# A change to a kernel

A Trainium2 kernel in raw Bass. Each change is traced through the code before it is run; then its result is given, and at the end why.

## The reference

~~~python
import numpy as np
import jax
import jax.numpy as jnp
def _softmax(x, axis=-1):
    return jax.nn.softmax(x, axis=axis)
def _gelu(x):
    return jax.nn.gelu(x, approximate=True)
def _silu(x):
    return jax.nn.silu(x)
def _sigmoid(x):
    return jax.nn.sigmoid(x)
def _layernorm(x, axis=-1, eps=1e-05):
    m = jnp.mean(x, axis=axis, keepdims=True)
    v = jnp.var(x, axis=axis, keepdims=True)
    return (x - m) / jnp.sqrt(v + eps)
def _scatter_add(tgt, idx, src, axis=0):
    return tgt.at[idx].add(src)
def _segment_sum(src, seg, n):
    return jax.ops.segment_sum(src, seg, n)
kernel_name = 'mk_adj_ffn_d1_adj_r2_8df035'
def setup_inputs(seed: int=0):
    np.random.seed(seed)
    _w = jnp.asarray
    def _rec_inputs():
        import jax
        import jax.numpy as jnp
        _gk = jax.random.key(seed)
        x = 4.136e-05 + 0.9999 * jax.random.normal(jax.random.fold_in(_gk, 1), (4096, 256), jnp.float32)
        _a = jax.random.bernoulli(jax.random.fold_in(_gk, 2), 0.000488281, (4096, 4096))
        _a = jnp.logical_or(_a, jnp.swapaxes(_a, -1, -2))
        _a = jnp.logical_or(_a, jnp.eye(4096, dtype=bool))
        _af = _a.astype(jnp.float32)
        adj = _af
        return (x, adj)
    x, adj = _rec_inputs()
    def _L0_gnn_setup():
        import jax, jax.numpy as jnp
        import numpy as np
        N = 8192
        D_IN = 256
        D_OUT = 256
        AVG_DEG = 32.0
        key = jax.random.key(seed)
        k1, k2, k3, k4 = jax.random.split(key, 4)
        p = AVG_DEG / N
        adjacency = (jax.random.uniform(k1, (N, N)) < p).astype(jnp.float32)
        adjacency = jnp.maximum(adjacency, adjacency.T)
        node_degree = jnp.sum(adjacency, axis=1, keepdims=True) + 1.0
        x = jax.random.normal(k2, (N, D_IN), dtype=jnp.float32)
        W = jax.random.normal(k3, (D_IN, D_OUT), dtype=jnp.float32) * (1.0 / np.sqrt(D_IN))
        b = jax.random.normal(k4, (D_OUT,), dtype=jnp.float32) * 0.01
        return {'x': x, 'adjacency': adjacency, 'node_degree': node_degree, 'W': W, 'b': b}
    _L0_gnn_all = _L0_gnn_setup()
    _L0_gnn_in = {k: v for k, v in _L0_gnn_all.items() if k in ('W', 'b')}
    del _L0_gnn_all
    def _L0_ffn_setup():
        import jax, jax.numpy as jnp
        import numpy as np
        IN_DIM = 256
        HID = 512
        E = 16
        TOPK = 2
        key = jax.random.key(seed)
        ks = jax.random.split(key, 8)
        s = 0.02
        x = jax.random.normal(ks[0], (4, 1024, IN_DIM), dtype=jnp.float32)
        Wr = jax.random.normal(ks[1], (IN_DIM, E), dtype=jnp.float32) * s
        br = jnp.zeros((E,), dtype=jnp.float32)
        W1 = jax.random.normal(ks[2], (E, IN_DIM, HID), dtype=jnp.float32) * s
        b1 = jnp.zeros((E, HID), dtype=jnp.float32)
        W2 = jax.random.normal(ks[3], (E, HID, IN_DIM), dtype=jnp.float32) * s
        b2 = jnp.zeros((E, IN_DIM), dtype=jnp.float32)
        return {'x': x, 'Wr': Wr, 'br': br, 'W1': W1, 'b1': b1, 'W2': W2, 'b2': b2}
    _L0_ffn_all = _L0_ffn_setup()
    _L0_ffn_in = {k: v for k, v in _L0_ffn_all.items() if k in ('Wr', 'br', 'W1', 'b1', 'W2', 'b2')}
    del _L0_ffn_all
    return {'x': x, 'adj': adj, 'L0_gnn_W': _L0_gnn_in['W'], 'L0_gnn_b': _L0_gnn_in['b'], 'L0_ffn_Wr': _L0_ffn_in['Wr'], 'L0_ffn_br': _L0_ffn_in['br'], 'L0_ffn_W1': _L0_ffn_in['W1'], 'L0_ffn_b1': _L0_ffn_in['b1'], 'L0_ffn_W2': _L0_ffn_in['W2'], 'L0_ffn_b2': _L0_ffn_in['b2']}
def reference(x, adj, L0_gnn_W, L0_gnn_b, L0_ffn_Wr, L0_ffn_br, L0_ffn_W1, L0_ffn_b1, L0_ffn_W2, L0_ffn_b2):
    import jax
    import jax.numpy as jnp
    def _L0_gnn_ref(x, adjacency, node_degree, W, b):
        import jax, jax.numpy as jnp
        import numpy as np
        N = 8192
        D_IN = 256
        D_OUT = 256
        AVG_DEG = 32.0
        n = adjacency.shape[0]
        a_hat = adjacency + jnp.eye(n, dtype=adjacency.dtype)
        dinv = jax.lax.rsqrt(node_degree)
        a_norm = dinv * a_hat * dinv
        pooled = a_norm @ x + x
        return jax.nn.relu(pooled @ W + b)
    def _L0_ffn_ref(x, Wr, br, W1, b1, W2, b2):
        import jax, jax.numpy as jnp
        import numpy as np
        IN_DIM = 256
        HID = 512
        E = 16
        TOPK = 2
        token_shape = x.shape[:-1]
        xf = x.reshape(-1, x.shape[-1])
        T = xf.shape[0]
        logits = xf @ Wr + br
        probs = jax.nn.softmax(logits, axis=-1)
        topk_w, topk_idx = jax.lax.top_k(probs, TOPK)
        topk_w = topk_w / jnp.maximum(topk_w.sum(-1, keepdims=True), 1e-09)
        combine = jnp.zeros((T, E), dtype=xf.dtype).at[jnp.arange(T)[:, None], topk_idx].add(topk_w)
        y = jnp.zeros_like(xf)
        for e in range(E):
            h = jax.nn.gelu(xf @ W1[e] + b1[e], approximate=False)
            o = h @ W2[e] + b2[e]
            y = y + combine[:, e:e + 1] * o
        y = xf + y
        return y.reshape(*token_shape, IN_DIM)
    deg = jnp.maximum((adj != 0).astype(jnp.float32).sum(-1), 1.0)
    x = x + _L0_gnn_ref(_layernorm(x, axis=-1), adj, deg[..., None], L0_gnn_W, L0_gnn_b)
    x = x + _L0_ffn_ref(_layernorm(x, axis=-1)[None], L0_ffn_Wr, L0_ffn_br, L0_ffn_W1, L0_ffn_b1, L0_ffn_W2, L0_ffn_b2)[0]
    return x
_drawn_inputs = setup_inputs
def setup_inputs(seed=0):
    import zlib
    import numpy as np
    out = dict(_drawn_inputs(seed))
    spreads = {'L0_ffn_br': (0.0, 0.287), 'L0_ffn_b1': (0.0, 0.8), 'L0_ffn_b2': (0.0, 0.272)}
    factors = {'L0_gnn_b': 8.0}
    for name, (base, spread) in spreads.items():
        noise = np.random.default_rng([zlib.crc32(name.encode()), seed]).standard_normal(out[name].shape)
        drawn = base * np.exp(spread * noise) if base else spread * noise
        out[name] = jnp.asarray(drawn.astype(out[name].dtype))
    for name, factor in factors.items():
        out[name] = (out[name] * factor).astype(out[name].dtype)
    return out
~~~

## The kernel

This version passes the check below. Parts that the changes do not touch are left out, as marked.

~~~python
from contextlib import ExitStack
import numpy as np
import concourse.bass as bass
from concourse import mybir
ALU = mybir.AluOpType
ACT = mybir.ActivationFunctionType
AX_X = mybir.AxisListType.X
F32 = mybir.dt.float32
F16 = mybir.dt.float16
I32 = mybir.dt.int32
U32 = mybir.dt.uint32
P = 128
N = 4096
D = 256
E = 16
H = 512
TOPK = 2
T = N // P
DC = D // P
HC = H // P
CH = 4
CW = N // CH
JC = CW // P
AB = 4
DEPTH = 2
LAG = 6
XR = 4
SG = 2.0 ** 8
QUEUE = ((0, 1), (2, 3))
PADS = ((0, 4), (4, 8), (8, 16))
TURN = 2
Q = 4
PQ = P // Q
RUN = 4
WE = 2 * (DC * H + HC * D)
EARLY = E // 2
G = 2 * CH
GRAPH = 4
XC = CH
XT = T // XC
HW = D + 2
EPS = 1e-5
CAP = N
BLOCKS = N * TOPK // P + E - 1
U = 8
ROUNDS = (BLOCKS + U - 1) // U
LATE = 4
ROOM = CAP + P
PLACES = E * ROOM + P
RW = 272
SX = 2.0 ** 11
SY = 2.0 ** 9
SW = 2.0 ** 8
SH = 2.0 ** 6
def build(nc, x, adj, gnn_W, gnn_b, Wr, br, W1, b1, W2, b2, out):
    ctx = ExitStack()
    def sb(name, shape, dt):
        return ctx.enter_context(nc.sbuf_tensor(name, shape, dt))
    def sem(name):
        return ctx.enter_context(nc.semaphore(name))
    rows = nc.dram_tensor("rows", (PLACES, RW), F32, kind="Internal").ap()
# ... lines 62 to 66 left out
    yh, yl = yparts[:, :, 0:HW], yparts[:, :, HW:HW + D]
    def w_at(e, which, part):
        return e * WE + (2 * which + part) * DC * H
    abuf = sb("abuf", [P, AB * Q * CW], F16)
    arrived = abuf[:, :].rearrange("p (k a w) -> p k a w", k=AB, a=Q)
    b1all = abuf[:, :].bitcast(F32)
# ... lines 73 to 86 left out
    pad = sb("pad", [P, RW], F32)
# ... lines 88 to 101 left out
    before = sb("before", [P, P], F16)
# ... lines 103 to 109 left out
    xf_twice = [xf[:, k, :].unsqueeze(1).broadcast_to([P, TOPK, D]) for k in range(2)]
# ... lines 111 to 114 left out
    dif8 = sb("dif8", [P, XT], F32)
    minus = sb("minus", [P, T], F32)
    shift0 = sb("shift0", [P, T], F32)
    pooled = sb("pooled", [P, D], F32)
    x1 = orows[:, 0, :]
    xfT = orows[:, 1, :]
    parts = [feat[:, k, :, 0:D].bitcast(F16).rearrange("p k (v d) -> p v k d", v=2) for k in range(2)]
    rowinfo = feat[:, :, :, D:D + 2]
    pad_at = sb("pad_at", [1, E], I32)
    warm = sb("warm", [P, 1], F32)
    base = [orows[:, 7 - k, :] for k in range(2)]
    deg = sb("deg", [P, 2], F32)
    bst = sb("bst", [P, 6], F32)
    mv = sb("mv", [P, 2], F32)
    vr = sb("vr", [P, 2], F32)
    bs = sb("bs", [P, 2], F32)
    lg = sb("lg", [P, E], F32)
    ex2 = sb("ex2", [P, 1], F32)
    p8 = sb("p8", [P, 8], F32)
# ... lines 134 to 153 left out
    banks = [ctx.enter_context(nc.psum_tensor(f"bank{i}", [P, 512], F32)) for i in range(8)]
    ps_P = banks[0]
# ... lines 156 to 164 left out
    S = {}
    def ev(name):
        if name not in S:
            S[name] = sem(name)
        return S[name]
    def after(eng, name, t):
        eng.wait_ge(ev(name), t + 1)
    def passed(eng):
        eng.sem_inc(ev("passed"), 1)
    CONSTANTS = 14
    base_out = [sem(f"base_out{k}") for k in range(2)]
    x_in = [sem(f"x_in{c}") for c in range(XC)]
    a_in = [sem(f"a_in{k}") for k in range(AB)]
    w_in = [sem(f"w_in{k}") for k in range(2)]
    w_late = [sem(f"w_late{k}") for k in range(2)]
    listed = [sem(f"listed{c}") for c in range(2)]
    padded = [sem(f"padded{k}") for k in range(len(PADS))]
    xg_in = [sem(f"xg_in{c}") for c in range(U)]
    added = [sem(f"added{k}") for k in range(2)]
    def after_added(eng, q, r):
        n = q * (U // 2) + r // 2
        eng.wait_ge(added[r % 2], (n + 1) * 16)
    def landed(eng, sems, q, r):
        eng.wait_ge(sems[r], (q + 1) * 16)
# ... lines 189 to 191 left out
    def load_adj(eng, i, k, b):
        eng.dma_start(arrived[b * PQ:(b + 1) * PQ, k % AB, :, :],
                      adj_v[bass.ds(pair(i, k), 1), k % 2, b, :, :, :].rearrange("n i a c -> i (n a) c"))\
           .then_inc(a_in[k % AB], 16)
    def load_x(eng, c, b):
        eng.dma_start(xin[b * PQ:(b + 1) * PQ, c * XT:(c + 1) * XT, :].rearrange("p (n h) d -> p n (h d)", h=2),
                      x_v[b][:, c * XT // 2:(c + 1) * XT // 2, :]).then_inc(x_in[c], 16)
# ... lines 199 to 202 left out
    def tile(i, k):
        return i * RUN + k
    def pair(i, k):
        return i * (RUN // 2) + k // 2
    def chunk(k, c, ahead):
        return k + (c + ahead) // CH, (c + ahead) % CH
    def over_tiles(eng, step):
        for k in range(RUN):
            step(0, k)
        with eng.Fori(1, T // RUN - 1) as i:
            for k in range(RUN):
                step(i, k)
        for k in range(RUN + DEPTH):
            step(T // RUN - 1, k)
    def is_(t, cond):
        return cond(t) if isinstance(t, int) else True
    def over_blocks(eng, step):
        for q in range(LATE):
            for r in range(U):
                step(q, r)
        with eng.Fori(LATE, ROUNDS - 1) as q:
            for r in range(U):
                step(q, r)
        for r in range(BLOCKS + 2 - U * (ROUNDS - 1)):
            step(ROUNDS - 1, r)
    def late(q, r):
        return (U * q + r) // 2 if isinstance(q, int) and r % 2 and U * q + r < 4 * (E - EARLY) else None
    def w_dram(e, which):
        return (W1, W2)[which][bass.ds(e, 1), :, :].rearrange("a (c p) n -> p (a c) n", p=P)
    def staged(slot, which):
        return wst[:, slot, :].rearrange("p (c n) -> p c n", c=(DC, HC)[which])
    def shift(q, r, k):
        return q + (r + k) // U, (r + k) % U
    def exists(q, r):
        return not isinstance(q, int) or 0 <= U * q + r < BLOCKS
    def blk(q, r):
        return q * U + r
    def fixed(q):
        return isinstance(q, int) and q == 0
    def is_block(at, q, r):
        return isinstance(at[0], int) and at == (q, r)
    def in_table(q, r):
        return blk(q, r) - U
    def write_pads(eng, which):
        eng.wait_ge(ev("counted_out"), 1)
        for e in range(*PADS[which]):
            at_place = eng.value_load(pad_at[0:1, e:e + 1], min_val=e * ROOM, max_val=e * ROOM + CAP)
            eng.dma_start(rows[bass.ds(at_place, P), :], pad[:, :]).then_inc(padded[which], 16)
    def after_pads(eng, which):
        first, end = PADS[which]
        eng.wait_ge(padded[which], 16 * (end - first))
    block = ctx.enter_context(nc.Block())
    @block.sync
    def _(sp):
        for b in QUEUE[0]:
            load_x(sp, 0, b)
        sp.dma_start(wg_arrival, gnn_W.rearrange("(c p) n -> p c n", p=P)).then_inc(ev("w_gnn_in"), 16)
        for b in QUEUE[0]:
            load_x(sp, 1, b)
        for dst, src in consts:
            sp.dma_start(dst, src).then_inc(ev("consts_in"), 16)
        for c in (2, 3):
            for b in QUEUE[0] + QUEUE[1]:
                load_x(sp, c, b)
        def store_base(i, k):
            after(sp, "base_made", tile(i, k))
            sp.dma_start(out_v[bass.ds(pair(i, k), 1), k % 2, :, :, :].rearrange("n a i d -> (n a) i d"), base[k % 2])\
              .then_inc(base_out[k % 2], 16)
        def load_b1():
            sp.wait_ge(ev("at_made"), T * CH)
            b1_v = b1.rearrange("(c e) h -> c (e h)", c=CH).unsqueeze(1)
            n = E * H // CH
            for c in range(CH):
                sp.dma_start(b1all[:, c * n:(c + 1) * n], b1_v[c].broadcast_to([P, n])).then_inc(ev("b1_in"), 16)
        def step(i, k):
            t = tile(i, k)
            if is_(t, lambda t: 2 <= t < T + 2):
                store_base(i, k - 2)
            if isinstance(t, int) and t == T:
                load_b1()
            if isinstance(t, int) and t == 0:
                sp.wait_ge(ev("b2_cut"), 1)
                after(sp, "b2_zeros", 0)
                sp.dma_start(b2hl[E:2 * E, :], b2l).then_inc(ev("b2_in"), 16)
            if k % 2 == 0 and is_(t, lambda t: t < T):
                which = k // 2
                if is_(i, lambda i: i >= 1):
                    sp.wait_ge(ev("w_cut"), i * 2 + which - 1)
                sp.dma_start(staged(which, which), w_dram(i, which)).then_inc(w_in[which], 16)
        over_tiles(sp, step)
        def load_block(q, r):
            if not isinstance(q, int) or q > 0:
                after_added(sp, q - 1, r)
            if fixed(q):
                row = r * ROOM
            else:
                passed(sp)
                row = sp.value_load(tab[0:1, bass.ds(in_table(q, r), 1)], min_val=0, max_val=PLACES - P)
            sp.dma_start(xg[r], rows[bass.ds(row, P), :]).then_inc(xg_in[r], 16)
        def load_late(j):
            sp.wait_ge(ev("w_cut"), 2 * EARLY + (j - 1 if j >= 2 else 0))
            sp.dma_start(staged(j % 2, j % 2), w_dram(EARLY + j // 2, j % 2)).then_inc(w_late[j % 2], 16)
        AHEAD = 4
        def bstep(q, r):
            if late(q, r) is not None and late(q, r) + 2 < 2 * (E - EARLY):
                load_late(late(q, r) + 2)
            nxt = shift(q, r, AHEAD)
            if is_block(nxt, 0, PADS[1][0]):
                after_pads(sp, 1)
            if is_block(nxt, 1, 0):
                after(sp, "table_made", 0)
                sp.wait_ge(ev("spare_pads"), 16)
                after_pads(sp, 2)
            if exists(*nxt):
                load_block(*nxt)
        load_late(0)
        load_late(1)
        write_pads(sp, 0)
        for odd in (0, 1):
            sp.wait_ge(listed[odd], 16 * TOPK * T // 2)
        sp.wait_ge(ev("multiplied"), T * CH)
        after_pads(sp, 0)
        for r in range(AHEAD):
            load_block(0, r)
        over_blocks(sp, bstep)
        for b in (BLOCKS - 2, BLOCKS - 1):
            after_added(sp, *divmod(b, U))
    @block.tensor
    def _(pe):
        def own_product(t):
            if is_(t, lambda t: t >= 1):
                after(pe, "own_copied", t - 1)
            pe.matmul(ps_Z[:, 0:D], gb_ones[:, :], gbm[:, :], start=True, stop=False)
            high, low = own_parts(t)
            pe.matmul(ps_Z[:, 0:D], id16[:, :], high, start=False, stop=False)
            pe.matmul(ps_Z[:, 0:D], id16[:, :], low, start=False, stop=True).then_inc(ev("own_made"), 1)
        def xf_T(s, odd):
            after(pe, "xf_made", s)
            if is_(s, lambda s: s >= 1):
                after(pe, "xf_T_copied", s - 1)
            for c in range(DC):
                mm = pe.transpose(ps_X[:, c * P:(c + 1) * P], xf[:, odd, c * P:(c + 1) * P], id32[:, :])
            mm.then_inc(ev("xf_T"), 1)
        def logits(r):
            after(pe, "xf_T_copied", r)
            if is_(r, lambda r: r >= 1):
                after(pe, "lg_made", r - 1)
            for c in range(DC):
                mm = pe.matmul(ps_S[:, 0:E], xfT[:, c * P:(c + 1) * P], wr[:, c, :], start=c == 0, stop=c == DC - 1)
            mm.then_inc(ev("logits"), 1)
        def rank(v, odd):
            after(pe, "mask_made", v)
            pe.matmul(ps_P[:, 0:E], before[:, :], msk[:, odd, :], start=False, stop=True, skip_group_check=True)\
              .then_inc(ev("ranked"), 1)
        def count(v, odd):
            after(pe, "place_read", v)
            pe.matmul(ps_P[:, 0:E], rest[:, :], msk[:, odd, :], start=False, stop=True, skip_group_check=True)\
              .then_inc(ev("counted"), 1)
        def own_parts(t):
            return [part.rearrange("p n d -> p (n d)")
                    for part in (yh[:, bass.ds(t, 1), 0:D], yl[:, bass.ds(t, 1), :])]
        def own_rows(t, odd):
            for part in own_parts(t):
                pe.matmul(ps_acc[odd][:, 0:D], id16[:, :], part, start=False, stop=False)
# ... lines 367 to 378 left out
        def x_T(n):
            after(pe, "x_normed", n)
            if n >= 2:
                after(pe, "x_T_copied", n - 2)
            for c in range(DC):
                mm = pe.transpose(ps_xT[n % 2][:, c * P:(c + 1) * P], xn[:, n % XR, c * P:(c + 1) * P], id32[:, :])
            mm.then_inc(ev("x_T"), 1)
# ... lines 386 to 410 left out
        def step(i, k):
            t, odd = tile(i, k), k % 2
            s, r = t - 1, t - 2
            has_t = is_(t, lambda t: 1 <= t < T)
            has_s = is_(s, lambda s: 0 <= s < T)
            has_r = is_(r, lambda r: 0 <= r < T)
            for g in range(G):
                c, half = divmod(g, 2)
                if has_t and not half:
                    pe.wait_ge(ev("at_made"), t * CH + c + 1)
                    if c == 0 and is_(t, lambda t: t >= 2):
                        after(pe, "pooled", t - 2)
                if has_t:
                    for j in range(g * JC // 2, (g + 1) * JC // 2):
                        neighbours(odd, j)
                if g == 0 and has_t:
                    own_rows(t, odd)
                    own_product(t)
                if g == 4 and has_r:
                    rank(r, odd)
                if g == 5 and has_s:
                    xf_T(s, 1 - odd)
                if g == 6 and has_r:
                    count(r, odd)
                if g == 7 and has_s:
                    logits(s)
        pe.wait_ge(ev("constants"), CONSTANTS)
        pe.wait_ge(ev("w_gnn_in"), 16)
        pe.matmul(ps_P[:, 0:E], ones16[:, :], firsts[:, :], start=True, stop=True)
        first_tile()
        over_tiles(pe, step)
        def tokens_T(q, r):
            landed(pe, xg_in, q, r)
            for c in range(2 * DC):
                mm = pe.transpose(q_x[r % 2][:, c * P:(c + 1) * P], xg16[r][:, c * P:(c + 1) * P], id16[:, :])
            mm.then_inc(ev("tokens_T"), 1)
        expert = {}
        def expert_of(q, r):
            if fixed(q):
                return r
            return pe.value_load(tab[0:1, bass.ds(in_table(q, r) + P, 1)], min_val=0, max_val=E - 1)
# ... lines 452 to 463 left out
                    n += 1
            mm.then_inc(ev("hidden"), 1)
        def hidden_T(q, r):
            after(pe, "gelued", blk(q, r))
            for c in range(HC):
                mm = pe.transpose(q_g[r % 2][:, c * P:(c + 1) * P], hg[r % 2][:, c * P:(c + 1) * P], id32[:, :])
            mm.then_inc(ev("hidden_T"), 1)
        def expert_out(q, r):
            e = expert[r] if r < U - 2 else expert_of(q, r)
            after(pe, "low_cut", blk(q, r))
            if not isinstance(q, int) or blk(q, r) >= 2:
                after(pe, "weighted", blk(q, r) - 2)
            n = 0
            pe.matmul(q_o[r % 2][:, 0:D], sel[:, bass.ds(e, 1)].broadcast_to([P, P]), b2hl[:, :], start=True, stop=False)
            for c in range(HC):
                high, low = hh[:, r % 2, c * P:(c + 1) * P], hl[:, r % 2, c * P:(c + 1) * P]
                wh = wall[:, bass.ds(w_at(e, 1, 0) + c * D, D)]
                wl = wall[:, bass.ds(w_at(e, 1, 1) + c * D, D)]
                for a, w in ((high, wh), (high, wl), (low, wh)):
                    mm = pe.matmul(q_o[r % 2][:, 0:D], a, w, start=False, stop=n == 3 * HC - 1)
                    n += 1
            mm.then_inc(ev("expert_out"), 1)
        pe.wait_ge(ev("table_step"), 14)
        for k, c in enumerate((3, 4)):
            mm = pe.matmul(ps_R[0:1, k * P:(k + 1) * P], tbl[:, c:c + 1], id32[:, :], start=True, stop=True)
        mm.then_inc(ev("table_T"), 1)
        after(pe, "earlier_ready", 0)
        pe.matmul(ps_S[0:1, 0:P], tbl[:, 5:6], id32[:, :], start=True, stop=True).then_inc(ev("earlier_T"), 1)
        after(pe, "table_made", 0)
        after(pe, "earlier_made", 0)
        pe.wait_ge(ev("b2_in"), 16)
        pe.wait_ge(ev("sel_made"), 3)
        tokens_T(0, 0)
        def bstep(q, r):
            prev, prev2, nxt = shift(q, r, -1), shift(q, r, -2), shift(q, r, 1)
            if exists(q, r):
                hidden(q, r)
            if exists(*nxt):
                tokens_T(*nxt)
# ... lines 503 to 508 left out
    def _(act):
        def cut_high_weights(i, which):
            act.wait_ge(w_in[which], i * 16 + 16)
            n = DC * H
            act.activation(wall[:, bass.ds(w_at(i, which, 0), n)], wst[:, which, :], ACT.Copy, scale=SW)\
               .then_inc(ev("w_high"), 1)
        def copy_xf_T(r):
            after(act, "xf_T", r)
            if is_(r, lambda r: r >= 1):
                after(act, "logits", r - 1)
            act.activation(xfT, ps_X[:, 0:D], ACT.Copy).then_inc(ev("xf_T_copied"), 1)
        def copy_own(t):
            after(act, "own_made", t)
            if is_(t, lambda t: t >= 1):
                after(act, "pooled", t - 1)
            act.activation(qs, ps_Z[:, 0:D], ACT.Copy, scale=1.0 / SY).then_inc(ev("own_copied"), 1)
        def high_part(i, k):
            r = tile(i, k)
            after(act, "xf_made", r)
            if is_(r, lambda r: r >= 2):
                act.wait_ge(listed[k % 2], pair(i, k) * 16 * TOPK)
            act.activation(parts[k % 2][:, 0, :, :], xf_twice[k % 2], ACT.Copy)\
               .then_inc(ev("high_made"), 1)
        def place_numbers(i, k):
            r = tile(i, k)
            after(act, "place_sum", r)
            if is_(r, lambda r: r >= 2):
                act.wait_ge(listed[k % 2], pair(i, k) * 16 * TOPK)
            act.activation(posi[:, k % 2, :], posf[:, :], ACT.Copy).then_inc(ev("placed"), 1)
# ... lines 538 to 546 left out
        def exps(v):
            after(act, "top_l", v)
            if is_(v, lambda v: v >= 1):
                after(act, "weight_put", v - 1)
            act.activation(ex2[:, :], p8[:, 0:1], ACT.Exp, scale=-1.0, bias=p8[:, 1:2]).then_inc(ev("exps_made"), 1)
        def normalize(n):
            if n % XT == 0:
                after(act, "x_shift", n // XT)
            if n >= XR:
                after(act, "x_T", n - XR)
            act.activation(xn[:, n % XR, :], xin[:, n, :], ACT.Identity, scale=rstd[:, n:n + 1], bias=shift0[:, n:n + 1])\
               .then_inc(ev("x_normed"), 1)
        def copy_x_T(n):
            after(act, "x_T", n)
            if n >= 2:
                after(act, "y_made", n - 2)
            act.activation(xnT[:, n % 2, :], ps_xT[n % 2][:, 0:D], ACT.Copy).then_inc(ev("x_T_copied"), 1)
        def high_y(n):
            after(act, "y_made", n)
            act.activation(yh[:, n, 0:D], ps_Y[n % 2][:, 0:D], ACT.Copy, scale=SY).then_inc(ev("y_high"), 1)
# ... lines 567 to 569 left out
        for n in range(T + 2):
# ... lines 571 to 576 left out
            if n == 2:
                act.wait_ge(ev("consts_in"), 16 * len(consts))
                act.activation(gbm[:, :], gb, ACT.Copy, scale=SG).then_inc(ev("gb_high"), 1)
        after(act, "b2_zeros", 0)
        act.activation(b2hl[0:E, :], b2s, ACT.Copy, scale=SW).then_inc(ev("b2_high"), 1)
        def step(i, k):
            t = tile(i, k)
            s, r = t - 1, t - 2
            has_s = is_(s, lambda s: 0 <= s < T)
            has_r = is_(r, lambda r: 0 <= r < T)
            if has_r:
                high_part(i, k - 2)
                exps(r)
            if is_(t, lambda t: t < T):
                copy_own(t)
            if has_s:
                make_base(i, k - 1)
            if has_r:
                place_numbers(i, k - 2)
            if has_s:
                copy_xf_T(s)
            if k % 2 == 1 and is_(t, lambda t: t < T):
                cut_high_weights(i, k // 2)
        over_tiles(act, step)
        act.activation(warm[:, :], mhalf[:, 0:1], ACT.Gelu).then_inc(ev("gelu_warm"), 1)
        write_pads(act, 1)
        write_pads(act, 2)
        after(act, "x1_made", T - 1)
        act.wait_ge(ev("multiplied"), T * CH)
        def cut_high_late(j):
            act.wait_ge(w_late[j % 2], j // 2 * 16 + 16)
            n = DC * H
            a = w_at(EARLY + j // 2, j % 2, 0)
            act.activation(wall[:, a:a + n], wst[:, j % 2, :], ACT.Copy, scale=SW).then_inc(ev("w_high"), 1)
        def gelu(q, r):
            after(act, "biased", blk(q, r))
            act.activation(hg[r % 2], hg[r % 2], ACT.Gelu).then_inc(ev("gelued"), 1)
        def cut_high(q, r):
            after(act, "hidden_T", blk(q, r))
            if not isinstance(q, int) or blk(q, r) >= 2:
                after(act, "expert_out", blk(q, r) - 2)
            act.activation(hh[:, r % 2, :], q_g[r % 2][:, :], ACT.Copy, scale=SH).then_inc(ev("high_cut"), 1)
# ... lines 619 to 628 left out
    def _(dve):
        V = dve
        def stats_of(c, k):
            if k == 0:
                V.wait_ge(x_in[c], 16 * Q)
            V.bn_stats(st6[:, c, k, :], xin[:, c * XT + k, :]).then_inc(ev("bn"), 1)
        def stats(c):
# ... lines 636 to 638 left out
            V.tensor_tensor(mean[:, c * XT:(c + 1) * XT], m_e, m_o, ALU.add).then_inc(ev("mean_sum"), 1)
            V.tensor_tensor(dif8[:, :], m_e, m_o, ALU.subtract).then_inc(ev("dif"), 1)
            V.tensor_tensor(var8[:, c, :], v_e, v_o, ALU.add).then_inc(ev("var_sum"), 1)
            after(V, "mean_sum", c)
# ... lines 643 to 657 left out
        def transpose_chunk(i, k, c):
            n = tile(i, k) * CH + c
            V.wait_ge(a_in[k % AB], (tile(i, k) - k % AB) * (16 * Q // AB) + 16 * Q)
            if is_(n, lambda n: n >= CH):
                V.wait_ge(ev("multiplied"), n - CH + 1)
            V.transpose(at[:, c, :].bitcast(I32).rearrange("p (n a i) -> p a n i", a=Q, i=PQ),
                        arrived[:, k % AB, :, c * CW // CH:(c + 1) * CW // CH].bitcast(I32)
                        .rearrange("p a (n q) -> p a n q", q=PQ))\
             .then_inc(ev("at_made"), 1)
        def low_y(n):
            after(V, "y_high", n)
            V.scalar_tensor_tensor(out=yl[:, n, :], in0=ps_Y[n % 2][:, 0:D], scalar=SY, in1=yh[:, n, 0:D],
                                   op0=ALU.mult, op1=ALU.subtract).then_inc(ev("y_low"), 1)
# ... lines 671 to 690 left out
        V.scalar_tensor_tensor(out=b2l, in0=b2s, scalar=SW, in1=b2hl[0:E, :],
                               op0=ALU.mult, op1=ALU.subtract).then_inc(ev("b2_cut"), 1)
        def degree(s, odd):
            V.wait_ge(ev("multiplied"), s * CH + CH)
            V.tensor_scalar(deg[:, 0:1], ps_acc[odd][:, D:D + 1], 1.0, SY, ALU.max, ALU.mult).then_inc(ev("degree"), 1)
        def one_over_degree(s):
            after(V, "degree", s)
            V.reciprocal(deg[:, 1:2], deg[:, 0:1]).then_inc(ev("dinv"), 1)
        def pool_y(s, odd):
            after(V, "own_copied", s)
            after(V, "dinv", s)
            V.scalar_tensor_tensor(out=pooled[:, :], in0=ps_acc[odd][:, 0:D], scalar=deg[:, 1:2], in1=qs,
                                   op0=ALU.mult, op1=ALU.add).then_inc(ev("pooled"), 1)
        def residual(s):
            after(V, "pooled", s)
            if is_(s, lambda s: s >= 1):
                after(V, "base_made", s - 1)
            V.scalar_tensor_tensor(out=x1, in0=pooled[:, :], scalar=0.0,
                                   in1=xin[:, bass.ds(s, 1), :].rearrange("p n d -> p (n d)"),
                                   op0=ALU.max, op1=ALU.add).then_inc(ev("x1_made"), 1)
        def x1_stats(s):
            after(V, "x1_made", s)
            V.bn_stats(bst[:, :], x1).then_inc(ev("x1_stats"), 1)
        def x1_aggr(s):
            after(V, "x1_stats", s)
            passed(V)
            V.bn_aggr(mv[:, :], bst[:, :]).then_inc(ev("x1_aggr"), 1)
        def x1_var(s):
            after(V, "x1_aggr", s)
            V.tensor_scalar(vr[:, 0:1], mv[:, 1:2], EPS, SX ** -2, ALU.add, ALU.mult).then_inc(ev("x1_var"), 1)
        def cut_low_weights(i, which):
            after(V, "w_high", i * 2 + which)
            n = DC * H
            V.scalar_tensor_tensor(out=wall[:, bass.ds(w_at(i, which, 1), n)], in0=wst[:, which, :], scalar=SW,
                                   in1=wall[:, bass.ds(w_at(i, which, 0), n)],
                                   op0=ALU.mult, op1=ALU.subtract).then_inc(ev("w_cut"), 1)
# ... lines 727 to 737 left out
        def add_router_bias(r):
            after(V, "logits", r)
            V.scalar_tensor_tensor(out=lg[:, :], in0=ps_S[:, 0:E], scalar=1.0 / SX, in1=brb[:, :],
                                   op0=ALU.mult, op1=ALU.add).then_inc(ev("lg_made"), 1)
        def top_values(r):
            after(V, "lg_made", r)
            if is_(r, lambda r: r >= 1):
                after(V, "exps_made", r - 1)
            passed(V)
            V.max(p8[:, :], lg[:, :]).then_inc(ev("top_l"), 1)
        def top_indices(r):
            after(V, "top_l", r)
            passed(V)
            V.max_index(i8[:, :], p8[:, :], lg[:, :]).then_inc(ev("top_i"), 1)
        def index_numbers(r):
            after(V, "top_i", r)
            V.tensor_copy(i2[:, :], i8[:, 0:2]).then_inc(ev("top_if"), 1)
        def one_hots(r, odd):
            after(V, "top_if", r)
            V.tensor_tensor(oh[:, odd, :, :], iota_e[:, :].unsqueeze(1).broadcast_to([P, 2, E]),
                            i2[:, :].unsqueeze(2).broadcast_to([P, 2, E]), ALU.is_equal).then_inc(ev("hot"), 1)
        def mask(r, odd):
            after(V, "hot", r)
            if is_(r, lambda r: r >= 2):
                after(V, "counted", r - 2)
            V.tensor_tensor(msk[:, odd, :], oh[:, odd, 0, :], oh[:, odd, 1, :], ALU.add).then_inc(ev("mask_made"), 1)
        def put_places(i, j):
            v, odd = tile(i, j), j % 2
            after(V, "ranked", v)
            V.tensor_tensor(junk[:, :, :], oh[:, odd, :, :], ps_P[:, 0:E].unsqueeze(1).broadcast_to([P, 2, E]), ALU.mult)\
             .then_inc(ev("place_read"), 1)
            after(V, "exps_made", v)
            V.tensor_scalar(sc[:, 0:1], ex2[:, :], 1.0, 1e-9, ALU.add, ALU.max).then_inc(ev("top_sum"), 1)
            after(V, "place_read", v)
            if is_(v, lambda v: v >= 2):
                V.wait_ge(listed[odd], pair(i, j) * 16 * TOPK)
            if is_(v, lambda v: v >= 1):
                after(V, "placed", v - 1)
            V.tensor_reduce(posf[:, :], junk[:, :, :], AX_X, ALU.add).then_inc(ev("place_sum"), 1)
            after(V, "top_sum", v)
            V.reciprocal(sc[:, 1:2], sc[:, 0:1]).then_inc(ev("top_inv"), 1)
            V.tensor_copy(rowinfo[:, odd, :, 0].bitcast(I32), ids[:, bass.ds(v, 1)].broadcast_to([P, TOPK]))\
             .then_inc(ev("rows_put"), 1)
            after(V, "top_inv", v)
            V.tensor_scalar(rowinfo[:, odd, 0, 1:2], sc[:, 1:2], 1.0 / (SH * SW), None, ALU.mult)\
             .then_inc(ev("weight0_put"), 1)
            V.tensor_scalar(rowinfo[:, odd, 1, 1:2], ex2[:, :], sc[:, 1:2], 1.0 / (SH * SW), ALU.mult, ALU.mult)\
             .then_inc(ev("weight_put"), 1)
        V.wait_ge(ev("constants"), CONSTANTS)
        V.wait_ge(ev("consts_in"), 16 * len(consts))
        V.tensor_scalar(odd_p[:, :], iota_p[:, :], 0.5, -0.25, ALU.mult, ALU.add).then_inc(ev("odd_step"), 1)
        after(V, "odd_step", 0)
        V.tensor_scalar(odd_p[:, :], odd_p[:, :], 2.0 ** 23, None, ALU.add).then_inc(ev("odd_step"), 1)
        after(V, "odd_step", 1)
        V.tensor_scalar(odd_p[:, :], odd_p[:, :], 2.0 ** 23, -2.0, ALU.subtract, ALU.mult).then_inc(ev("odd_step"), 1)
        after(V, "odd_step", 2)
        V.tensor_scalar(odd_p[:, :], odd_p[:, :], iota_p[:, 0:1], None, ALU.add).then_inc(ev("odd_step"), 1)
        def step(i, k):
            t, odd = tile(i, k), k % 2
            s, r = t - 1, t - 2
            has_s = is_(s, lambda s: 0 <= s < T)
            has_r = is_(r, lambda r: 0 <= r < T)
            def turn(j):
                k2, c2 = chunk(k, j, TURN)
                if is_(tile(i, k2), lambda t2: 1 <= t2 < T):
                    transpose_chunk(i, k2, c2)
            if has_s:
                degree(s, 1 - odd)
            if has_r:
                add_router_bias(r)
            if has_s:
                one_over_degree(s)
            if has_r:
                top_values(r)
            if has_s:
                pool_y(s, 1 - odd)
            if has_r:
                top_indices(r)
            if has_s:
                residual(s)
            if has_r:
                index_numbers(r)
            if has_s:
                x1_stats(s)
            if has_r:
                one_hots(r, odd)
            if has_s:
                x1_aggr(s)
            if has_r:
                mask(r, odd)
            if has_s:
                x1_var(s)
            turn(0)
            if has_s:
                norm_x1(s, 1 - odd)
            turn(1)
            if has_r:
                put_places(i, k - 2)
            turn(2)
            turn(3)
            if k % 2 == 1 and is_(t, lambda t: t < T):
                cut_low_weights(i, k // 2)
        over_tiles(V, step)
        after(V, "counted", T - 1)
        V.tensor_copy(pad_at[:, :], ps_P[0:1, 0:E]).then_inc(ev("counted_out"), 1)
        V.tensor_copy(run[:, :], ps_P[:, 0:E]).then_inc(ev("run_copied"), 1)
        after(V, "run_copied", 0)
        V.tensor_scalar(cnt[:, :], run[:, :], P / 2 - 0.5, 1.0 / P, ALU.add, ALU.mult).then_inc(ev("table_step"), 1)
        V.wait_ge(ev("table_step"), 1)
        V.tensor_scalar(cnt[:, :], cnt[:, :], 2.0 ** 23, None, ALU.add).then_inc(ev("table_step"), 1)
        V.wait_ge(ev("table_step"), 2)
        V.scalar_tensor_tensor(out=nblk[:, :], in0=cnt[:, :], scalar=2.0 ** 23, in1=first_block[:, :],
                               op0=ALU.subtract, op1=ALU.subtract).then_inc(ev("table_step"), 1)
        V.wait_ge(ev("table_step"), 3)
        V.tensor_scalar(nblk[:, :], nblk[:, :], 0.0, None, ALU.max).then_inc(ev("table_step"), 1)
        V.wait_ge(ev("table_step"), 4)
        V.wait_ge(ev("w_cut"), 2 * EARLY)
# ... lines 855 to 864 left out
        V.tensor_tensor_reduce(out=junk[:, 0, :], in0=cum[:, :], in1=nblk[:, :], scale=1.0, scalar=0.0,
                               op0=ALU.mult, op1=ALU.add, accum_out=tbl[:, 1:2]).then_inc(ev("table_step"), 1)
# ... lines 867 to 873 left out
        V.scalar_tensor_tensor(out=tbl[:, 3:4], in0=tbl[:, 0:1], scalar=float(ROOM), in1=tbl[:, 2:3],
                               op0=ALU.mult, op1=ALU.add).then_inc(ev("table_step"), 1)
# ... lines 876 to 879 left out
        V.tensor_copy(tab[:, :], ps_R[0:1, 0:2 * P]).then_inc(ev("table_made"), 1)
# ... lines 881 to 893 left out
        V.tensor_copy(earlier[:, :], ps_S[0:1, 0:P]).then_inc(ev("earlier_made"), 1)
# ... lines 895 to 898 left out
        def copy_tokens_T(q, r):
            after(V, "tokens_T", blk(q, r))
            if not isinstance(q, int) or blk(q, r) >= 2:
                after(V, "hidden", blk(q, r) - 2)
            V.tensor_copy(xgT[:, r % 2, :], q_x[r % 2][:, 0:2 * D]).then_inc(ev("tokens_T_copied"), 1)
        def expert_of(q, r):
            if fixed(q):
                return r
            return V.value_load(tab[0:1, bass.ds(in_table(q, r) + P, 1)], min_val=0, max_val=E - 1)
        def bias1(q, r, e):
            after(V, "hidden", blk(q, r))
            if not isinstance(q, int) or blk(q, r) >= 2:
                after(V, "hidden_T", blk(q, r) - 2)
            V.scalar_tensor_tensor(out=hg[r % 2], in0=q_h[r % 2][:, :], scalar=1.0 / (SX * SW),
                                   in1=b1all[:, bass.ds(e * H, H)],
                                   op0=ALU.mult, op1=ALU.add).then_inc(ev("biased"), 1)
        def cut_low(q, r):
            after(V, "high_cut", blk(q, r))
            V.scalar_tensor_tensor(out=hl[:, r % 2, :], in0=q_g[r % 2][:, :], scalar=SH, in1=hh[:, r % 2, :],
                                   op0=ALU.mult, op1=ALU.subtract).then_inc(ev("low_cut"), 1)
        def weigh(q, r):
            after(V, "expert_out", blk(q, r))
            if not isinstance(q, int) or q > 0:
                after_added(V, q - 1, r)
            V.tensor_scalar(orow[r], q_o[r % 2][:, 0:D], info[r][:, 1:2].bitcast(F32), None, ALU.mult)\
             .then_inc(ev("weighted"), 1)
        def cut_low_late(j):
            after(V, "w_high", 2 * EARLY + j)
            n = DC * H
            a, b = w_at(EARLY + j // 2, j % 2, 0), w_at(EARLY + j // 2, j % 2, 1)
            V.scalar_tensor_tensor(out=wall[:, b:b + n], in0=wst[:, j % 2, :], scalar=SW, in1=wall[:, a:a + n],
                                   op0=ALU.mult, op1=ALU.subtract).then_inc(ev("w_cut"), 1)
# ... lines 931 to 947 left out
    def _(pool):
        L = pool
# ... lines 950 to 954 left out
        L.affine_select(out=id32[:, :], in_=id32[:, :], compare_op=ALU.not_equal, fill=1.0, base=0,
                        pattern=[[-1, P]], channel_multiplier=1).then_inc(ev("p_id32"), 1)
        L.wait_ge(ev("p_id32"), 2)
        L.tensor_copy(id16[:, :], id32[:, :]).then_inc(ev("constants"), 1)
        L.wait_ge(ev("p_ones16"), 1)
        L.affine_select(out=before[:, :], in_=ones16[:, :], compare_op=ALU.is_gt, fill=0.0, base=0,
                        pattern=[[1, P]], channel_multiplier=-1).then_inc(ev("constants"), 1)
        L.iota(iota_e[:, :], [[1, E]], base=0, channel_multiplier=0, allow_small_or_imprecise_dtypes=True)\
         .then_inc(ev("constants"), 1)
        L.iota(iota_p[:, :], [[0, 1]], base=0, channel_multiplier=1, allow_small_or_imprecise_dtypes=True)\
         .then_inc(ev("constants"), 1)
        for a in range(Q):
            L.wait_ge(ev("constants"), 4 + a)
            L.iota(ids[a * PQ:(a + 1) * PQ, :], [[2 * PQ, T // 2], [1, 2]], base=a * CW, channel_multiplier=2)\
             .then_inc(ev("constants"), 1)
        L.wait_ge(ev("constants"), 4 + Q)
        L.affine_select(out=rest[:, :], in_=ones16[:, :], compare_op=ALU.is_ge, fill=0.0, base=0,
                        pattern=[[-1, P]], channel_multiplier=1).then_inc(ev("constants"), 1)
        L.iota(run[:, :], [[ROOM, E]], base=0, channel_multiplier=0, allow_small_or_imprecise_dtypes=True)\
         .then_inc(ev("p_run"), 1)
        after(L, "p_run", 0)
        L.affine_select(out=run[:, :], in_=run[:, :], compare_op=ALU.is_ge, fill=0.0, base=0,
                        pattern=[[0, E]], channel_multiplier=-1).then_inc(ev("p_run"), 1)
        after(L, "p_run", 1)
        L.tensor_copy(firsts[:, :], run[:, :]).then_inc(ev("constants"), 1)
        for half in (0, 1):
            L.iota(first_block[:, half * EARLY:E - EARLY + half * EARLY], [[ROOM // P, EARLY]],
                   base=half * EARLY * ROOM // P + 1 - half, channel_multiplier=0,
                   allow_small_or_imprecise_dtypes=True).then_inc(ev("constants"), 1)
        L.memset(mhalf[:, :], -0.5).then_inc(ev("constants"), 1)
        L.memset(pad[:, :], 0.0).then_inc(ev("pad_zero"), 1)
        L.memset(feat[:, :, :, D:RW], 0.0).then_inc(ev("constants"), 1)
        after(L, "pad_zero", 0)
        L.iota(pad[:, D:D + 1].bitcast(I32), [[0, 1]], base=N, channel_multiplier=1).then_inc(ev("pad_made"), 1)
        L.memset(sel[:, :], 0.0).then_inc(ev("sel_made"), 1)
        for k in range(2):
            L.wait_ge(ev("sel_made"), 1 + k)
            L.affine_select(out=sel[:, :], in_=sel[:, :], compare_op=ALU.not_equal, fill=SH, base=-E * k,
                            pattern=[[-1, E]], channel_multiplier=1).then_inc(ev("sel_made"), 1)
        def rstd0(c):
            after(L, "var_ready", c)
# ... lines 996 to 1008 left out
        after(L, "pad_made", 0)
        L.dma_start(rows[E * ROOM:PLACES, :], pad[:, :]).then_inc(ev("spare_pads"), 16)
        L.wait_ge(ev("constants"), CONSTANTS)
        L.memset(tri, 1.0).then_inc(ev("tri_ones"), 1)
        after(L, "tri_ones", 0)
        L.affine_select(out=tri, in_=tri, compare_op=ALU.is_ge, fill=0.0, base=0,
                        pattern=[[1, E], [-1, E]], channel_multiplier=0).then_inc(ev("tri_made"), 1)
        def more_adj(i, k):
            t = tile(i, k)
            if is_(t, lambda t: t >= AB):
                L.wait_ge(ev("at_made"), t * CH - (AB - 1) * CH)
            for b in range(Q):
                load_adj(L, i, k, b)
        def rstd1(s):
            after(L, "x1_var", s)
            L.tensor_tensor(vr[:, 1:2], vr[:, 0:1], mhalf[:, 0:1], ALU.pow).then_inc(ev("x1_rstd"), 1)
        def low_part(s, odd):
            after(L, "high_made", s)
            L.tensor_tensor(parts[odd][:, 1, :, :], xf_twice[odd], parts[odd][:, 0, :, :], ALU.subtract)\
             .then_inc(ev("low_made"), 1)
        def list_tokens(s, odd):
            after(L, "placed", s)
            after(L, "rows_put", s)
            after(L, "weight0_put", s)
            after(L, "weight_put", s)
            after(L, "high_made", s)
            after(L, "low_made", s)
            passed(L)
            for k in range(TOPK):
                at_place = bass.IndirectOffsetOnAxis(ap=posi[:, odd, k:k + 1].bitcast(U32), axis=0)
                L.indirect_dma_start(rows, at_place, feat[:, odd, k, :], None).then_inc(listed[odd], 16)
        def step(i, k):
            t, odd = tile(i, k), k % 2
            s, r = t - 1, t - 2
            if is_(t, lambda t: t + AB - 1 < T):
                more_adj(i, k + AB - 1)
            if is_(s, lambda s: 0 <= s < T):
                rstd1(s)
            if is_(r, lambda r: 0 <= r < T):
                low_part(r, odd)
                list_tokens(r, odd)
        over_tiles(L, step)
        for k in range(2):
            L.wait_ge(base_out[k], 16 * T // 2)
        def add_results(q, r):
            after(L, "weighted", blk(q, r))
            if not isinstance(q, int) or blk(q, r) >= 2:
                after_added(L, *shift(q, r, -2))
            if fixed(q):
# ... lines 1058 to 1066 left out
        def bstep(q, r):
            prev2 = shift(q, r, -2)
            if is_block(prev2, 1, 0):
                after(L, "earlier_made", 0)
            if exists(*prev2):
                add_results(*prev2)
        over_blocks(L, bstep)
    ctx.close()
_INS = ['x', 'adj', 'L0_gnn_W', 'L0_gnn_b', 'L0_ffn_Wr', 'L0_ffn_br', 'L0_ffn_W1', 'L0_ffn_b1', 'L0_ffn_W2', 'L0_ffn_b2']
_OUTS = [((N, D), 'float32')]
def kernel(**inputs):
# ... lines 1078 to 1083 left out
    for name in _INS:
        a = _np.ascontiguousarray(inputs[name])
        arrays[f"in_{name}_dram"] = a
        args.append(nc.dram_tensor(f"in_{name}_dram", a.shape, _mybir.dt.from_np(a.dtype), kind="ExternalInput").ap())
    for i, (shape, dtype) in enumerate(_OUTS):
        dt = _mybir.dt.from_np(_np.dtype(dtype))
        args.append(nc.dram_tensor(f"out_{i}_dram", shape, dt, kind="ExternalOutput").ap())
# ... lines 1091 to 1095 left out
~~~

## The check

Each version is built for the chip and then run in the instruction-level simulator with its race detector on. The run must end, and the outputs must be finite and agree with the reference within bounds. A version can fail by a data race, a semaphore race, a deadlock, NaN or inf, wrong values, a read of memory that it has not written, or a refusal by the build. The simulator fills memory that was never written with NaN and refuses most reads of bytes that still belong to an earlier tile.

## Change 1, to the kernel above

~~~diff
--- before.py
+++ after.py
@@ -27,7 +27,7 @@
 XR = 4
 SG = 2.0 ** 8
 QUEUE = ((0, 1), (2, 3))
-PADS = ((0, 4), (4, 8), (8, 16))
+PADS = ((0, 2), (2, 4), (4, 6), (6, 8), (8, 16))
 TURN = 2
 Q = 4
 PQ = P // Q
@@ -121,6 +121,7 @@
     parts = [feat[:, k, :, 0:D].bitcast(F16).rearrange("p k (v d) -> p v k d", v=2) for k in range(2)]
     rowinfo = feat[:, :, :, D:D + 2]
     pad_at = sb("pad_at", [1, E], I32)
+    pad_least = sb("pad_least", [1, E], F32)
     warm = sb("warm", [P, 1], F32)
     base = [orows[:, 7 - k, :] for k in range(2)]
     deg = sb("deg", [P, 2], F32)
@@ -171,7 +172,7 @@
         eng.wait_ge(ev(name), t + 1)
     def passed(eng):
         eng.sem_inc(ev("passed"), 1)
-    CONSTANTS = 14
+    CONSTANTS = 16
     base_out = [sem(f"base_out{k}") for k in range(2)]
     x_in = [sem(f"x_in{c}") for c in range(XC)]
     a_in = [sem(f"a_in{k}") for k in range(AB)]
@@ -264,22 +265,24 @@
         for c in (2, 3):
             for b in QUEUE[0] + QUEUE[1]:
                 load_x(sp, c, b)
+        after(sp, "pad_made", 0)
+        sp.dma_start(rows[0:U * ROOM, :].rearrange("(e r) w -> r e w", r=ROOM)[0:P, :, :],
+                     pad[:, :].unsqueeze(1).broadcast_to([P, U, RW])).then_inc(ev("first_pads"), 16)
         def store_base(i, k):
             after(sp, "base_made", tile(i, k))
             sp.dma_start(out_v[bass.ds(pair(i, k), 1), k % 2, :, :, :].rearrange("n a i d -> (n a) i d"), base[k % 2])\
               .then_inc(base_out[k % 2], 16)
-        def load_b1():
-            sp.wait_ge(ev("at_made"), T * CH)
-            b1_v = b1.rearrange("(c e) h -> c (e h)", c=CH).unsqueeze(1)
+        b1_v = b1.rearrange("(c e) h -> c (e h)", c=CH).unsqueeze(1)
+        def load_b1(c):
+            sp.wait_ge(ev("at_made"), (T - AB + c + 1) * CH)
             n = E * H // CH
-            for c in range(CH):
-                sp.dma_start(b1all[:, c * n:(c + 1) * n], b1_v[c].broadcast_to([P, n])).then_inc(ev("b1_in"), 16)
+            sp.dma_start(b1all[:, c * n:(c + 1) * n], b1_v[c].broadcast_to([P, n])).then_inc(ev("b1_in"), 16)
         def step(i, k):
             t = tile(i, k)
             if is_(t, lambda t: 2 <= t < T + 2):
                 store_base(i, k - 2)
-            if isinstance(t, int) and t == T:
-                load_b1()
+            if isinstance(t, int) and T - 2 <= t < T + 2:
+                load_b1(t - T + 2)
             if isinstance(t, int) and t == 0:
                 sp.wait_ge(ev("b2_cut"), 1)
                 after(sp, "b2_zeros", 0)
@@ -307,21 +310,20 @@
             if late(q, r) is not None and late(q, r) + 2 < 2 * (E - EARLY):
                 load_late(late(q, r) + 2)
             nxt = shift(q, r, AHEAD)
-            if is_block(nxt, 0, PADS[1][0]):
-                after_pads(sp, 1)
+            if fixed(q) and r < len(PADS) - 1:
+                write_pads(sp, r)
             if is_block(nxt, 1, 0):
                 after(sp, "table_made", 0)
                 sp.wait_ge(ev("spare_pads"), 16)
-                after_pads(sp, 2)
+                for which in range(len(PADS)):
+                    after_pads(sp, which)
             if exists(*nxt):
                 load_block(*nxt)
         load_late(0)
         load_late(1)
-        write_pads(sp, 0)
         for odd in (0, 1):
             sp.wait_ge(listed[odd], 16 * TOPK * T // 2)
         sp.wait_ge(ev("multiplied"), T * CH)
-        after_pads(sp, 0)
         for r in range(AHEAD):
             load_block(0, r)
         over_blocks(sp, bstep)
@@ -470,6 +472,9 @@
             mm.then_inc(ev("hidden_T"), 1)
         def expert_out(q, r):
             e = expert[r] if r < U - 2 else expert_of(q, r)
+            if is_block((q, r), 0, 0):
+                after(pe, "table_made", 0)
+                after(pe, "earlier_made", 0)
             after(pe, "low_cut", blk(q, r))
             if not isinstance(q, int) or blk(q, r) >= 2:
                 after(pe, "weighted", blk(q, r) - 2)
@@ -489,8 +494,6 @@
         mm.then_inc(ev("table_T"), 1)
         after(pe, "earlier_ready", 0)
         pe.matmul(ps_S[0:1, 0:P], tbl[:, 5:6], id32[:, :], start=True, stop=True).then_inc(ev("earlier_T"), 1)
-        after(pe, "table_made", 0)
-        after(pe, "earlier_made", 0)
         pe.wait_ge(ev("b2_in"), 16)
         pe.wait_ge(ev("sel_made"), 3)
         tokens_T(0, 0)
@@ -599,8 +602,7 @@
                 cut_high_weights(i, k // 2)
         over_tiles(act, step)
         act.activation(warm[:, :], mhalf[:, 0:1], ACT.Gelu).then_inc(ev("gelu_warm"), 1)
-        write_pads(act, 1)
-        write_pads(act, 2)
+        write_pads(act, len(PADS) - 1)
         after(act, "x1_made", T - 1)
         act.wait_ge(ev("multiplied"), T * CH)
         def cut_high_late(j):
@@ -783,6 +785,10 @@
              .then_inc(ev("weight0_put"), 1)
             V.tensor_scalar(rowinfo[:, odd, 1, 1:2], ex2[:, :], sc[:, 1:2], 1.0 / (SH * SW), ALU.mult, ALU.mult)\
              .then_inc(ev("weight_put"), 1)
+        def low_part(r, odd):
+            after(V, "high_made", r)
+            V.tensor_tensor(parts[odd][:, 1, :, :], xf_twice[odd], parts[odd][:, 0, :, :], ALU.subtract)\
+             .then_inc(ev("low_made"), 1)
         V.wait_ge(ev("constants"), CONSTANTS)
         V.wait_ge(ev("consts_in"), 16 * len(consts))
         V.tensor_scalar(odd_p[:, :], iota_p[:, :], 0.5, -0.25, ALU.mult, ALU.add).then_inc(ev("odd_step"), 1)
@@ -803,6 +809,8 @@
                     transpose_chunk(i, k2, c2)
             if has_s:
                 degree(s, 1 - odd)
+            if isinstance(r, int) and r == T - 1:
+                low_part(r, odd)
             if has_r:
                 add_router_bias(r)
             if has_s:
@@ -833,13 +841,15 @@
             turn(1)
             if has_r:
                 put_places(i, k - 2)
+            if isinstance(r, int) and r == T - 2:
+                low_part(r, odd)
             turn(2)
             turn(3)
             if k % 2 == 1 and is_(t, lambda t: t < T):
                 cut_low_weights(i, k // 2)
         over_tiles(V, step)
         after(V, "counted", T - 1)
-        V.tensor_copy(pad_at[:, :], ps_P[0:1, 0:E]).then_inc(ev("counted_out"), 1)
+        V.tensor_tensor(pad_at[:, :], ps_P[0:1, 0:E], pad_least[:, :], ALU.max).then_inc(ev("counted_out"), 1)
         V.tensor_copy(run[:, :], ps_P[:, 0:E]).then_inc(ev("run_copied"), 1)
         after(V, "run_copied", 0)
         V.tensor_scalar(cnt[:, :], run[:, :], P / 2 - 0.5, 1.0 / P, ALU.add, ALU.mult).then_inc(ev("table_step"), 1)
@@ -982,6 +992,9 @@
                    base=half * EARLY * ROOM // P + 1 - half, channel_multiplier=0,
                    allow_small_or_imprecise_dtypes=True).then_inc(ev("constants"), 1)
         L.memset(mhalf[:, :], -0.5).then_inc(ev("constants"), 1)
+        for first, end in ((0, U), (U, E)):
+            L.iota(pad_least[:, first:end], [[ROOM, end - first]], base=first * ROOM + (P if first == 0 else 0),
+                   channel_multiplier=0, allow_small_or_imprecise_dtypes=True).then_inc(ev("constants"), 1)
         L.memset(pad[:, :], 0.0).then_inc(ev("pad_zero"), 1)
         L.memset(feat[:, :, :, D:RW], 0.0).then_inc(ev("constants"), 1)
         after(L, "pad_zero", 0)
@@ -1033,6 +1046,8 @@
             after(L, "weight_put", s)
             after(L, "high_made", s)
             after(L, "low_made", s)
+            if isinstance(s, int) and s == 0:
+                L.wait_ge(ev("first_pads"), 16)
             passed(L)
             for k in range(TOPK):
                 at_place = bass.IndirectOffsetOnAxis(ap=posi[:, odd, k:k + 1].bitcast(U32), axis=0)
@@ -1044,8 +1059,9 @@
                 more_adj(i, k + AB - 1)
             if is_(s, lambda s: 0 <= s < T):
                 rstd1(s)
+            if is_(r, lambda r: 0 <= r < T - 2):
+                low_part(r, odd)
             if is_(r, lambda r: 0 <= r < T):
-                low_part(r, odd)
                 list_tokens(r, odd)
         over_tiles(L, step)
         for k in range(2):
~~~

### Trace

1. The diff, in order.
 - `PADS` goes from three ranges to five, so `padded` has five semaphores.
 - New SBUF tile `pad_least` [1,16] F32, 64 bytes. `CONSTANTS` 14 to 16.
 - SP: one DMA from `pad` into the first P rows of experts 0..7 in `rows`, counted on new `first_pads`.
 - SP: `load_b1` is split into four calls over `abuf` slots.
 - SP: `write_pads` 0..3 move into `bstep`; the waits on `padded` move to block (1,0).
 - PE: the `table_made`/`earlier_made` waits move into `expert_out(0,0)`.
 - ACT: only `write_pads(act, 4)` stays.
 - DVE: `low_part` for tiles 30 and 31; `pad_at` is a max with `pad_least`.
 - Pool: two iotas, a `first_pads` wait in `list_tokens(0)`, `low_part` limited to r < 30.

2. Is 16 the right count? The printed `constants` increments are id16, before, iota_e, iota_p, four ids, rest, firsts, two first_block, mhalf and feat, which make 14. The two new iotas make 16. Pool's own intermediate waits (4+a, 4+Q) precede the new iotas, so they still count what they counted.

3. `pad_least` values: e<8 gives e*4224+128, e>=8 gives e*4224; all are exact in fp32. DVE waits `constants` for 16 before its tile loop, far ahead of the max. That `tensor_tensor` has one PSUM input (`ps_P`) and one SBUF input, within the Trainium skill's limit of one PSUM tensor input for VectorE, and writes I32 to SBUF. The values lie between e*ROOM and e*ROOM+CAP, inside the bounds of `value_load`.

4. Do the early pads and the late ones cover the same rows as before? Expert e<8 with count 50: rows 50..127 keep `first_pads` contents, and the late pad goes to 128..255, unread. Count 200: the late pad covers 200..327, and the table block reads 128..255. So no late pad for experts 0..7 touches the rows of a round-0 block. The largest pad ends at e*ROOM+CAP+P = (e+1)*ROOM, so it does not enter the next expert. `first_block` has base 1 for the first half, so the table skips exactly those fixed first blocks.

5. Ordering of `first_pads` in DRAM. SP waits `pad_made`, which Pool's `pad` iota increments after `pad_zero`; Pool reaches it without needing any later SP work in the printed lines. `list_tokens(0)` waits `first_pads` for 16 before the first scatter, and every later scatter is issued by the same Pool queue behind that wait. The loads of round 0 wait for the full `listed` counts, whose scatters were issued after that wait. That closes both the write-write and the write-read pair. The shapes agree: destination [128,8,272], source a stride-0 broadcast to [128,8,272]. That is 1024 row runs over 16 engines, far below 65,535 each.

6. Late pads against readers. At `bstep(0,r)`, r=0..3, SP writes two pads each, then loads block 4+r, whose rows are disjoint by step 4. At `bstep(0,4)`, nxt is (1,0), and SP waits all five: 32 each for 0..3, 128 for the last. Only then does the first table load issue. Each `padded` semaphore has one issuing engine: SP for 0..3, ACT for 4. Nothing else in the printed code waits on them.

7. `load_b1`. One slot of `abuf` is 4096 F16, 8192 bytes; n = 2048 F32, 8192 bytes, so piece c is slot c. Its last tile is 28+c. The call at t=30+c waits `at_made` for (29+c)*4, meaning chunks through tile 28+c, the final reader of that slot; DVE increments in tile order. The last `load_adj` for slot c was itself awaited through `a_in` by that transpose. For c=3 the wait is 128, reached during DVE step 31. Could SP stall the others? At t=30 tile 28 is long turned, and the w load behind it is merely later. The total on `b1_in` remains 64; the waiting line is left out.

8. `low_part` on DVE. At t=32, r=30, odd=0; at t=33, r=31, odd=1; the parities match. `high_made` orders it after ACT's high part, and ACT waited `listed` for the earlier use of those rows. The operands are SBUF only.

9. Can `low_made` be met by the wrong engine? Pool makes increments 1..30, DVE 31 and 32. Suspicion: DVE's tile 30 increment lands before Pool's tile 29, so `list_tokens(29)` passes at 30 too early. Yet Pool's `low_part(29)` reads xf[1], which `norm_x1(31)` overwrites at DVE step 32, ahead of `low_part(30)`. The waits of `norm_x1` are left out, but that reuse existed before this change and had to be ordered in the passing version. Pool also issues `low_part(29)` before `list_tokens(29)`. So the increments stay in tile order.

10. Could DVE deadlock at t=33? `low_part(31)` needs ACT's high part at step 33, which needs `listed[1]` for 15*32 = 480, tiles through 29, and ACT's step 32. That step needs `place_sum(30)` from DVE step 32, already issued, and `xf_T(31)` from PE. PE's chain needs `mask_made(30)` and `xf_made(31)`, both from DVE step 32. Pool at step 32 does `rstd1(31)` before it blocks in `list_tokens(30)`. No cycle appears.

11. Moved PE waits. `expert_out(0,0)` waits both before its matmuls; the first PE reads of `tab` come at (0,8), that is (1,0), after it, because `fixed(q)` returns r. What now runs earlier? `tokens_T(0,0)` may write `q_x[0]` while DVE still reads `ps_S`. Later stages need `tokens_T_copied`, issued by DVE after its `earlier_made` copy, so hidden work should follow; the start of `hidden` is left out. The bank assignments of q_x, ps_R and ps_S are left out, so a bank conflict cannot be shown. The new position, just before q_o is written, fits those banks being q_o's.

12. Forecast: no printed line yields a failure. The riskiest new access is the early `tokens_T(0,0)` write, whose bank is not printed. Among accesses that can be checked, it is the late pads beside round-0 loads, closed by the `ALU.max` with `pad_least`. The version is expected to pass, with the unseen bank map as the remaining doubt.

Verdict before the run: it passes the check (chance of passing: 82 in 100).

### Result

The version passed the check.

## Why change 1 passed

A near version produced NaN or inf:

~~~text
NonfiniteError: rows has 29104 nan elements, 83.59375%
~~~

From that version to this one:

~~~diff
--- before.py
+++ after.py
@@ -173,5 +173,5 @@
     def passed(eng):
         eng.sem_inc(ev("passed"), 1)
-    CONSTANTS = 15
+    CONSTANTS = 16
     base_out = [sem(f"base_out{k}") for k in range(2)]
     x_in = [sem(f"x_in{c}") for c in range(XC)]
@@ -993,6 +993,7 @@
                    allow_small_or_imprecise_dtypes=True).then_inc(ev("constants"), 1)
         L.memset(mhalf[:, :], -0.5).then_inc(ev("constants"), 1)
-        L.iota(pad_least[:, :], [[ROOM, E]], base=P, channel_multiplier=0, allow_small_or_imprecise_dtypes=True)\
-         .then_inc(ev("constants"), 1)
+        for first, end in ((0, U), (U, E)):
+            L.iota(pad_least[:, first:end], [[ROOM, end - first]], base=first * ROOM + (P if first == 0 else 0),
+                   channel_multiplier=0, allow_small_or_imprecise_dtypes=True).then_inc(ev("constants"), 1)
         L.memset(pad[:, :], 0.0).then_inc(ev("pad_zero"), 1)
         L.memset(feat[:, :, :, D:RW], 0.0).then_inc(ev("constants"), 1)
~~~

The weak point is the first 128-row block of each expert in `rows`. For experts 0..7 the new `first_pads` DMA fills it before any scatter, because `list_tokens` waits `first_pads` at tile 0. Their late pads are now issued beside the round-0 loads with no wait between them, so they must start no earlier than `e*ROOM + P`. Experts 8..15 get no such prefill. Their only filler is the late pad, which must start at `e*ROOM + count`.

`ALU.max` with `pad_least` satisfies both, because the second iota has base `first * ROOM` with no `P`: the maximum then leaves the real count unchanged.

The near version used `base=P` for all 16 experts. An expert in 8..15 with fewer than 128 rows got its pad at 128..255, and the rows from count to 127 stayed unwritten. The message agrees: 29104 / 272 = 107 rows, and 107 / 128 = 83.59375%, so one block held 21 written rows and 107 unwritten ones. The expert is not named; it is one of 8..15 with 21 listed rows, since the two versions place the pads of experts 0..7 alike.

The deciding rule, that every row of a loaded block must be written first, comes from the check and the message. The place arithmetic comes from the code.

On a chip. No chip run of this version is shown, and a pass in the simulator leaves that open.

The trace in hindsight. Steps 3 and 4 decided it, but only half way. Step 3 gives "e>=8 gives e*4224" and step 4 works counts 50 and 200 for experts 0..7. Neither works a small count for experts 8..15, the case the near version broke: with 21 rows the pad must cover 21..148. Step 12 credits `ALU.max` with keeping late pads off round-0 blocks, without naming the second iota's missing `P`.

Steps 7, 9 and 11 rest in part on left-out lines: the `b1_in` wait, `norm_x1`, `hidden` and the bank map. For these inputs the pass settles the doubt of step 11 in the simulator only.

To carry over. When padding is split into an early fill for some groups and a clamped late fill for the rest, work a count below one block for a group on each side, and check that every row the block load reads has a writer.
